# A change to a kernel

A Trainium2 kernel in Tile for eight cores. Each change is traced through the code before it is run; then its result is given, and at the end why.

## The inputs

From the reference program:

~~~python
kernel_name = 'mk_macaron_d2_jaxref_r8_ea7215'
~~~

The reference program's inputs, by name, type and shape, before any split over the cores:

~~~text
L0_attn_x: bfloat16 [8, 512, 128]
L0_attn_Wq: bfloat16 [128, 128]
L0_attn_Wk: bfloat16 [128, 128]
L0_attn_Wv: bfloat16 [128, 128]
L0_attn_Wo: bfloat16 [128, 128]
L0_attn_bo: bfloat16 [128]
L0_ffn_Wr: bfloat16 [128, 32]
L0_ffn_br: bfloat16 [32]
L0_ffn_Wg_s: bfloat16 [128, 64]
L0_ffn_bg_s: bfloat16 [64]
L0_ffn_Wu_s: bfloat16 [128, 64]
L0_ffn_bu_s: bfloat16 [64]
L0_ffn_Wd_s: bfloat16 [64, 128]
L0_ffn_bd_s: bfloat16 [128]
L0_ffn_Wg: bfloat16 [32, 128, 64]
L0_ffn_bg: bfloat16 [32, 64]
L0_ffn_Wu: bfloat16 [32, 128, 64]
L0_ffn_bu: bfloat16 [32, 64]
L0_ffn_Wd: bfloat16 [32, 64, 128]
L0_ffn_bd: bfloat16 [32, 128]
L1_attn_w_qkv: bfloat16 [128, 384]
L1_attn_w_out: bfloat16 [128, 128]
L1_attn_b_out: bfloat16 [128]
L1_attn_gamma: bfloat16 [128]
L1_attn_beta: bfloat16 [128]
L1_ffn_W1: bfloat16 [8, 128, 512]
L1_ffn_b1: bfloat16 [8, 512]
L1_ffn_W2: bfloat16 [8, 512, 128]
L1_ffn_b2: bfloat16 [8, 128]
L1_ffn_Wr: bfloat16 [128, 8]
L1_ffn_br: bfloat16 [8]
~~~

## The kernel

This version passes the check below.

~~~python
from contextlib import nullcontext
import concourse.bass as bass
from concourse import mybir
F32 = mybir.dt.float32
BF = mybir.dt.bfloat16
I32 = mybir.dt.int32
ACT = mybir.ActivationFunctionType
ALU = mybir.AluOpType
AX = mybir.AxisListType
NT = 4
T = 512
TH = 256
STAGES = 6
RS8 = 0.35355339059327373
SMAX = 64.0
LAG = 3
SPEC = 8
def input_shard_spec():
    return {"L0_attn_x": (("core_a", "core_b", "hbm"), None, None)}
def kernel(tc, ins, outs):
    nc = tc.nc
    out = outs[0]
    row = lambda ap: ap.rearrange("(o e) -> o e", o=1)
    with (
        tc.sbuf_pool(name="const", bufs=1) as cp,
        tc.sbuf_pool(name="work", bufs=2) as wp,
        tc.psum_pool(name="pbig", bufs=3) as pbig,
        tc.psum_pool(name="pacc", bufs=1) as pacc,
        tc.psum_pool(name="pmisc", bufs=1) as pmisc,
        tc.tile_pool(name="dram", bufs=2, space=bass.MemoryType.DRAM) as dp,
    ):
        xb = cp.tile([128, NT, 128], BF, name="xb")
        xsrc = ins["L0_attn_x"][0].rearrange("(t p) d -> p t d", p=128)
        nc.sync.dma_start(out=xb[:, 0:2, :], in_=xsrc[:, 0:2, :])
        nc.scalar.dma_start(out=xb[:, 2:4, :], in_=xsrc[:, 2:4, :])
        junk = cp.tile([1, 1], F32, name="junk")
        junk0 = cp.tile([1, 1], F32, name="junk0")
        onej = cp.tile([1, 1], F32, name="onej")
        nc.vector.memset(junk0[:], 0.0)
        nc.scalar.activation(out=junk[:], in_=junk0[:], func=ACT.Silu)
        wr = cp.tile([128, 32], BF, name="wr")
        br = cp.tile([1, 32], BF, name="br")
        wg = cp.tile([128, 33, 64], BF, name="wg")
        wu = cp.tile([128, 33, 64], BF, name="wu")
        wd = cp.tile([128, 17, 128], BF, name="wd")
        bd = cp.tile([33, 128], BF, name="bd")
        def ld0(q):
            nc.sync.dma_start(out=wg[:, 8 * q:8 * q + 8, :], in_=ins["L0_ffn_Wg"][8 * q:8 * q + 8].rearrange("e h i -> h e i"))
            nc.scalar.dma_start(out=wu[:, 8 * q:8 * q + 8, :], in_=ins["L0_ffn_Wu"][8 * q:8 * q + 8].rearrange("e h i -> h e i"))
        def ld0d(q):
            nc.sync.dma_start(out=wd[:, 4 * q:4 * q + 4, :], in_=ins["L0_ffn_Wd"][8 * q:8 * q + 8].rearrange("(p e) i d -> (e i) p d", e=2))
        nc.sync.dma_start(out=wr[:], in_=ins["L0_ffn_Wr"][:, :])
        nc.scalar.dma_start(out=br[:], in_=row(ins["L0_ffn_br"][:]))
        wgp = cp.tile([128, 33, 64], BF, name="wgp")
        wup = cp.tile([128, 33, 64], BF, name="wup")
        ld0(0)
        for i, (w, nme) in enumerate(((wgp, "bg"), (wup, "bu"))):
            (nc.sync, nc.scalar)[i].dma_start(out=w[127:128, 0:32, :], in_=ins["L0_ffn_" + nme].rearrange("(o e) i -> o e i", o=1))
            nc.sync.dma_start(out=w[127:128, 32, :], in_=row(ins["L0_ffn_" + nme + "_s"][:]))
        ld0(1)
        ld0d(0)
        ld0(2)
        ld0(3)
        ld0d(1)
        nc.sync.dma_start(out=bd[0:32, :], in_=ins["L0_ffn_bd"][:, :])
        nc.sync.dma_start(out=bd[32:33, :], in_=row(ins["L0_ffn_bd_s"][:]))
        nc.sync.dma_start(out=wg[:, 32, :], in_=ins["L0_ffn_Wg_s"][:, :])
        nc.sync.dma_start(out=wu[:, 32, :], in_=ins["L0_ffn_Wu_s"][:, :])
        ld0d(2)
        ld0d(3)
        nc.sync.dma_start(out=wd[0:64, 16, :], in_=ins["L0_ffn_Wd_s"][:, :])
        wqk_raw = cp.tile([128, 4, 128], BF, name="wqk_raw")
        for i, nme in enumerate(["Wq", "Wk", "Wv", "Wo"]):
            nc.sync.dma_start(out=wqk_raw[:, i, :], in_=ins["L0_attn_" + nme][:, :])
        wv0, wo0 = wqk_raw[:, 2, :], wqk_raw[:, 3, :]
        bo0 = cp.tile([1, 128], BF, name="bo0")
        nc.sync.dma_start(out=bo0[:], in_=row(ins["L0_attn_bo"][:]))
        w1 = cp.tile([128, 8, 512], BF, name="w1")
        w1r = cp.tile([128, 8, 512], BF, name="w1r")
        w1p = w1
        w2 = cp.tile([128, 8, 4, 128], BF, name="w2")
        wr1 = cp.tile([128, 8], BF, name="wr1")
        wr1r = cp.tile([128, 8], BF, name="wr1r")
        wr1p = cp.tile([128, 8], BF, name="wr1p")
        b2 = cp.tile([8, 128], BF, name="b2")
        wqkv1 = cp.tile([128, 384], BF, name="wqkv1")
        qkv4 = wqkv1.rearrange("p (g j c d) -> p g j c d", g=4, j=4, c=3)
        wv1 = cp.tile([128, 16, 8], BF, name="wv1")
        wo1 = cp.tile([128, 128], BF, name="wo1")
        bo1 = cp.tile([1, 128], BF, name="bo1")
        gam = cp.tile([128, 128], BF, name="gam")
        bet = cp.tile([128, 128], BF, name="bet")
        identf = cp.tile([128, 128], F32, name="identf")
        mk = cp.tile([128, 16, 8], BF, name="mk")
        zz = cp.tile([128, 128], BF, name="zz")
        wqp = cp.tile([128, 2, 4, 4, 32], BF, name="wqp")
        wqp1 = cp.tile([128, 2, 4, 4, 32], BF, name="wqp1")
        qkc = cp.tile([128, 3], F32, name="qkc")
        ti = cp.tile([128, 3, 4, 8], F32, name="ti")
        pts = [cp.tile([128, 4, 2, 16, 32], BF, name="pts%d" % i) for i in range(3)]
        sel8 = cp.tile([8, 8, 128], BF, name="sel8")
        ident = cp.tile([128, 128], BF, name="ident")
        lmat = cp.tile([128, 128], BF, name="lmat")
        e127 = cp.tile([1, 128], BF, name="e127")
        ones = cp.tile([128, 128], BF, name="ones")
        zer = cp.tile([1, 128], BF, name="zer")
        mhalf = cp.tile([128, 2, 1], F32, name="mhalf")
        nc.vector.memset(ones[:], 1.0)
        nc.gpsimd.affine_select(out=ident[:], in_=ones[:], pattern=[[-1, 128]], base=0, channel_multiplier=1,
                                compare_op=ALU.is_equal, fill=0.0)
        lsel = nc.gpsimd.affine_select(out=lmat[:], in_=ident[:], pattern=[[0, 128]], base=127, channel_multiplier=-1,
                                compare_op=ALU.is_gt, fill=-1.0)
        nc.vector.memset(lmat[:, 127:128], 0.0)
        nc.vector.memset(e127[:], 0.0)
        nc.vector.memset(e127[:, 127:128], 1.0)
        nc.vector.memset(mhalf[:], -0.5)
        nc.vector.memset(zer[:], 0.0)
        x = [cp.tile([128, 2, 128], F32, name="x%d" % h) for h in range(2)]
        xnf = [cp.tile([128, 2, 128], BF, name="xnf%d" % h) for h in range(2)]
        for h in range(2):
            nc.vector.memset(xnf[h][:, :, 127:128], 1.0)
        def w_tile(shape, dt, name, h, bufs=1):
            return wp.tile(shape, dt, tag="%s_%d" % (name, h), name="%s_%d" % (name, h), bufs=bufs)
        def urgent(f):
            def g(*args, **kw):
                with tc.high_priority():
                    return f(*args, **kw)
            return g
        pows = []
        wbs = []
        stts = []
        tps = []
        def stats(src, h):
            st = w_tile([128, 2, 6], F32, "st", h)
            mv = w_tile([128, 2, 2], F32, "mv", h)
            rs = w_tile([128, 2, 1], F32, "rs", h)
            for t in range(2):
                nc.vector.bn_stats(out=st[:, t, :], in_=src[:, t, :])
            for t in range(2):
                nc.vector.bn_aggr(out=mv[:, t, :], in_=st[:, t, :])
            nc.vector.tensor_scalar(out=rs[:], in0=mv[:, :, 1:2], scalar1=1e-5, scalar2=None, op0=ALU.add)
            pows.append(nc.gpsimd.tensor_tensor(out=rs[:], in0=rs[:], in1=mhalf[:], op=ALU.pow))
            return mv, rs
        @urgent
        def ln(src, w, h, perm=False):
            mv, rs = stats(src, h)
            xn = w_tile([128, 2, 128], BF, "xn", h) if w == 128 else xnf[h]
            tp = pmisc.tile([128, 2, 128], BF, tag="misc", name="tp")
            xT = w_tile([128, TH], BF, "xT", h)
            for t in range(2):
                nc.vector.tensor_scalar(out=xn[:, t, 0:w], in0=src[:, t, 0:w], scalar1=mv[:, t, 0:1], scalar2=rs[:, t, 0:1],
                                        op0=ALU.subtract, op1=ALU.mult)
                tps.append(nc.tensor.transpose(tp[:, t, :], xn[:, t, :], ident[:]))
            nc.scalar.copy(out=xT[:], in_=tp[:].rearrange("p t d -> p (t d)"))
            if not perm:
                return xn, xT
            xq = w_tile([128, TH], BF, "xq", h)
            nc.vector.tensor_copy(out=xq[:].rearrange("p (b a r) -> p b a r", b=4, a=4),
                                  in_=tp[:].rearrange("p t d -> p (t d)").rearrange("p (r a b) -> p b a r", a=4, b=4))
            return xn, xT, xq
        def zero_acc(ps, r):
            nc.tensor.matmul(ps, lhsT=zer[:], rhs=r, start=True, stop=False, skip_group_check=True)
        def mm(o, l, r):
            nc.tensor.matmul(o, lhsT=l, rhs=r, start=False, stop=False, skip_group_check=True)
        wrp = cp.tile([128, 2, 32], BF, name="wrp")
        def prep0(q):
            n = 8 if q < 4 else 1
            s = slice(8 * q, 8 * q + n)
            ps = pbig.tile([128, 2, 8, 64], F32, tag="big", name="pw")
            for i, w in enumerate((wg, wu)):
                nc.tensor.matmul(ps[:, i, 0:n].rearrange("p e i -> p (e i)"), lhsT=lmat[:], rhs=w[:, s, :].rearrange("p e i -> p (e i)"), start=True, stop=True)
            nc.scalar.copy(out=wgp[0:127, s, :], in_=ps[0:127, 0, 0:n])
            nc.scalar.copy(out=wup[0:127, s, :], in_=ps[0:127, 1, 0:n])
        def prepr():
            ps = pmisc.tile([128, 32], F32, tag="misc", name="pr")
            nc.tensor.matmul(ps[:], lhsT=lmat[:], rhs=wr[:], start=True, stop=False)
            nc.tensor.matmul(ps[:], lhsT=e127[:], rhs=br[:], start=False, stop=True)
            nc.vector.tensor_copy(out=wrp[:, 0, :], in_=ps[:])
            nc.vector.tensor_tensor(out=wrp[:, 1, :], in0=ps[:], in1=wrp[:, 0, :], op=ALU.subtract)
        @urgent
        def router0(xTs, h):
            n = len(xTs)
            tag = h if n == 1 else 2
            lg = pmisc.tile([128, 2 * n, 32], F32, tag="misc", name="lg")
            for t in range(2 * n):
                for i in range(2):
                    nc.tensor.matmul(lg[:, t, :], lhsT=xTs[t // 2][:, t % 2 * 128:(t % 2 + 1) * 128], rhs=wrp[:, i, :], start=i == 0, stop=i == 1)
            lgs = w_tile([128, 2 * n, 32], F32, "lgs", tag)
            aff = w_tile([128, 2 * n, 32], F32, "aff", tag)
            msk = w_tile([128, 2 * n, 32], F32, "msk", tag)
            m8 = w_tile([128, 2 * n, 8], F32, "m8", tag)
            ww = w_tile([128, 2 * n, 33], BF, "ww", tag)
            sm = w_tile([128, 2 * n, 1], F32, "sm", tag)
            nc.scalar.activation(out=aff[:], in_=lg[:], func=ACT.Tanh, scale=0.5)
            nc.vector.tensor_copy(out=lgs[:], in_=lg[:])
            for t in range(2 * n):
                nc.vector.max(out=m8[:, t, :], in_=lgs[:, t, :])
            nc.vector.tensor_tensor(out=msk[:], in0=lgs[:], in1=m8[:, :, 7:8].to_broadcast([128, 2 * n, 32]), op=ALU.is_ge)
            nc.vector.scalar_tensor_tensor(out=aff[:], in0=aff[:], scalar=1.0, in1=msk[:], op0=ALU.add, op1=ALU.mult)
            nc.vector.reduce_sum(out=sm[:], in_=aff[:], axis=AX.X)
            nc.vector.tensor_scalar(out=sm[:], in0=sm[:], scalar1=2e-9, scalar2=None, op0=ALU.add)
            nc.vector.reciprocal(out=sm[:], in_=sm[:])
            nc.vector.memset(ww[:, :, 32:33], 0.5)
            nc.vector.scalar_tensor_tensor(out=ww[:, :, 0:32], in0=aff[:], scalar=0.5, in1=sm[:].to_broadcast([128, 2 * n, 32]),
                                           op0=ALU.mult, op1=ALU.mult)
            wtp = pmisc.tile([33, 2 * n, 128], BF, tag="misc", name="wtp")
            for t in range(2 * n):
                nc.tensor.transpose(wtp[:, t, :], ww[:, t, :], ident[:])
            res = []
            for i in range(n):
                wT = w_tile([33, TH], BF, "wT", h + i)
                nc.vector.tensor_copy(out=wT[:], in_=wtp[:, 2 * i:2 * i + 2].rearrange("p t d -> p (t d)"))
                wsc = dp.tile([32, TH], BF, tag="wsc%d" % (h + i), name="wsc")
                nc.sync.dma_start(out=wsc[:], in_=wT[0:32, :])
                wb = w_tile([128, 16, TH], BF, "wb", h + i)
                for q in range(2):
                    for e in range(2):
                        wbs.append(nc.sync.dma_start(out=wb[64 * e:64 * e + 64, 8 * q:8 * q + 8, :],
                                                     in_=wsc[:].rearrange("(p e) (o t) -> e o p t", e=2, o=1)[e, :, 8 * q:8 * q + 8, :].to_broadcast([64, 8, TH])))
                res.append((xTs[i], wT, wb))
            return res
        def ffn0_pre(src, h):
            return router0([ln(src, 127, h)[1]], h)[0]
        def ffn0_main(src, h, pre, last, pool_q, pe_after=None, act_after=None):
            xT, wT, wb = pre
            acc = pacc.tile([128, 2, 128], F32, tag="acc", name="acc")
            hs = [None] * 9
            def up(q):
                P, n = (128, 2) if q < 8 else (64, 1)
                gu = pbig.tile([128, 2, 2, TH], F32, tag="big", name="gu")
                with (tc.issue_after(pe_after) if pe_after is not None else nullcontext()):
                    for i, w in enumerate((wgp, wup)):
                        for j in range(n):
                            l = w[:, 4 * q + 2 * j:4 * q + 2 * j + 2, :].rearrange("p a b -> p (a b)") if q < 8 else w[:, 32, :]
                            nc.tensor.matmul(gu[0:P, i, j, :], lhsT=l, rhs=xT[:], start=True, stop=True)
                s = wp.tile([128, 2, TH], BF, tag="s", name="s", bufs=3)
                hh = wp.tile([128, 2, TH], BF, tag="h", name="h", bufs=12)
                with (tc.issue_after(act_after) if act_after is not None else nullcontext()):
                    nc.scalar.activation(out=s[0:P, 0:n], in_=gu[0:P, 0, 0:n], func=ACT.Silu)
                nc.vector.tensor_tensor(out=hh[0:P, 0:n], in0=gu[0:P, 1, 0:n], in1=s[0:P, 0:n], op=ALU.mult)
                hs[q] = hh
                last["s"] = s
            def down(q):
                P, n = (128, 2) if q < 8 else (64, 1)
                hh = hs[q]
                h2 = wp.tile([128, 2, TH], BF, tag="h2", name="h2", bufs=5)
                if q < 8:
                    eng = nc.gpsimd if q in pool_q else nc.vector
                    r = eng.tensor_tensor(out=h2[:], in0=wb[:, 2 * q:2 * q + 2, :], in1=hh[:], op=ALU.mult)
                    if eng is nc.gpsimd:
                        last["pool"] = r
                else:
                    nc.vector.tensor_scalar(out=h2[0:P, 0], in0=hh[0:P, 0], scalar1=0.5, scalar2=None, op0=ALU.mult)
                for j in range(n):
                    for t in range(2):
                        mm(acc[:, t, :], h2[0:P, j, t * 128:(t + 1) * 128], wd[0:P, 2 * q + j, :])
            order = [0, 1, 2, 3, 4, 5, 6, 8, 7]
            for i in range(9 + LAG):
                if i < 9:
                    up(order[i])
                if i == LAG - 1:
                    zero_acc(acc[:].rearrange("p t d -> p (t d)"), xT[0:1, :])
                    for t in range(2):
                        mm(acc[:, t, :], wT[:, t * 128:(t + 1) * 128], bd[:])
                if i >= LAG:
                    down(order[i - LAG])
                yield
            with tc.high_priority():
                nc.vector.tensor_tensor(out=x[h][:], in0=acc[:], in1=src, op=ALU.add)
        def vtok(V, xT, wv, h):
            ps = pmisc.tile([128, 2, 128], F32, tag="misc", name="vps")
            for t in range(2):
                nc.tensor.matmul(ps[:, t, :], lhsT=xT[:, t * 128:(t + 1) * 128], rhs=wv, start=True, stop=True)
            nc.vector.tensor_copy(out=V[:, 2 * h:2 * h + 2, :, 0:8], in_=ps[:].rearrange("p t (h d) -> p t h d", h=16))
        def proj(oT, wo, bo):
            ps = pmisc.tile([128, 2, 128], F32, tag="misc", name="ops")
            for t in range(2):
                nc.tensor.matmul(ps[:, t, :], lhsT=oT[:, t * 128:(t + 1) * 128], rhs=wo, start=True, stop=False)
                nc.tensor.matmul(ps[:, t, :], lhsT=ones[0:1, :], rhs=bo[:], start=False, stop=True)
            return ps
        qT0 = cp.tile([128, 4, T], BF, name="qT0")
        kT0 = cp.tile([128, 4, T], BF, name="kT0")
        qv = qT0[:].rearrange("p g (x r) -> p g x r", r=32)
        V0 = cp.tile([128, NT, 16, 9], BF, name="V0")
        V1 = cp.tile([128, NT, 16, 9], BF, name="V1")
        sq = cp.tile([128, 2, 2, 128], F32, name="sq")
        n2 = cp.tile([128, 2, NT, 16], F32, name="n2")
        def attn0_pre(h):
            xn, xT, xq = ln(x[h], 128, h, perm=True)
            yield
            for gp in range(2):
                if gp:
                    yield
                ps = pbig.tile([128, 2, 2, TH], F32, tag="big", name="qk")
                for i, rhs in enumerate((xq, xT)):
                    for j in range(2):
                        nc.tensor.matmul(ps[:, i, j, :], lhsT=wqp[:, i, 2 * gp + j].rearrange("p a b -> p (a b)"), rhs=rhs[:], start=True, stop=True)
                hi = wp.tile([128, 2, 2, TH], BF, tag="hi", name="hi", bufs=2)
                for i in range(2):
                    nc.scalar.activation(out=hi[:, i], in_=ps[:, i], func=ACT.Identity, bias=qkc[:, 0:1])
                nc.vector.scalar_tensor_tensor(out=qv[:, 2 * gp:2 * gp + 2, :, 16 * h:16 * h + 16], in0=hi[:, 0].rearrange("p j (x r) -> p j x r", r=16),
                                               scalar=qkc[:, 1:2], in1=ps[:, 0].rearrange("p j (x r) -> p j x r", r=16), op0=ALU.mult, op1=ALU.add)
                stts.append(nc.vector.scalar_tensor_tensor(out=kT0[:, 2 * gp:2 * gp + 2, TH * h:TH * h + TH], in0=hi[:, 1], scalar=qkc[:, 2:3], in1=ps[:, 1],
                                               op0=ALU.mult, op1=ALU.add))
            yield
            with tc.issue_after(stts[-1].ins):
                vtok(V0, xT, wv0, h)
            with tc.high_priority():
                qk = pmisc.tile([128, 2, 2, 128], F32, tag="misc", name="qkt")
                for i in range(2):
                    for t in range(2):
                        nc.tensor.matmul(qk[:, i, t, :], lhsT=xT[:, t * 128:(t + 1) * 128], rhs=wqk_raw[:, i, :], start=True, stop=True)
                nc.scalar.activation(out=sq[:], in_=qk[:], func=ACT.Square)
                nc.vector.reduce_sum(out=n2[:, :, 2 * h:2 * h + 2, :], in_=sq[:].rearrange("p i t (h d) -> p i t h d", d=8), axis=AX.X)
        @urgent
        def attn0_flag():
            n3 = cp.tile([128, 2, 16], F32, name="n3")
            n4 = cp.tile([16, 2], F32, name="n4")
            n5 = cp.tile([16, 1], BF, name="n5")
            fli = cp.tile([1, 1], I32, name="fli")
            nc.vector.reduce_max(out=n3[:], in_=n2[:].rearrange("p i t h -> p i h t"), axis=AX.X)
            ntp = pmisc.tile([16, 2, 128], F32, tag="misc", name="ntp")
            for i in range(2):
                nc.tensor.transpose(ntp[:, i, :], n3[:, i, :], identf[:])
            nc.vector.reduce_max(out=n4[:], in_=ntp[:], axis=AX.X)
            nc.vector.tensor_tensor(out=n4[:, 0:1], in0=n4[:, 0:1], in1=n4[:, 1:2], op=ALU.mult)
            nc.vector.tensor_scalar(out=n5[:], in0=n4[:, 0:1], scalar1=8.0 * SMAX * SMAX, scalar2=None, op0=ALU.is_le)
            fl = pmisc.tile([1, 1], F32, tag="misc", name="fl")
            nc.tensor.matmul(fl[:], lhsT=n5[:], rhs=ones[0:16, 0:1], start=True, stop=True)
            nc.vector.tensor_copy(out=fli[:], in_=fl[:])
            return nc.values_load(fli[0:1, 0:1], min_val=0, max_val=16)
        units = [(hp, k) for hp in range(8) for k in range(4)]
        exps = []
        def score0(i):
            hp, k = units[i]
            pt = pts[hp % 3]
            sc = pbig.tile([128, 2, 16, 32], F32, tag="big", name="st")
            for u in range(2):
                h = 2 * hp + u
                g, j = h // 4, h % 4
                m = nc.tensor.matmul(sc[:, u, :, 8 * k:32], lhsT=kT0[32 * j:32 * j + 25, g, k * 128:(k + 1) * 128],
                                     rhs=qv[32 * j:32 * j + 25, g, :, 8 * k:32], start=True, stop=True, tile_position=(32 * j, 0))
            a = nc.scalar.activation(out=pt[:, k, :, :, 8 * k:32], in_=sc[:, :, :, 8 * k:32], func=ACT.Exp, scale=RS8)
            dg = pt[:, k, :, :, 8 * k:8 * k + 8]
            nc.gpsimd.affine_select(out=dg, in_=dg, pattern=[[0, 2], [1, 4], [4, 4], [16, 8]], base=0,
                                    channel_multiplier=-1, compare_op=ALU.is_ge, fill=0.0)
            return m, a
        def softmax_fallback(safe):
            with tc.If(safe != 16):
                qn = cp.tile([128, NT, 128], BF, name="qn")
                kg = cp.tile([128, T], BF, name="kg")
                mp = cp.tile([128, NT, 4, 32], BF, name="mp")
                nc.vector.memset(mp[:], 0.0)
                with tc.For_i(0, 4, 1) as g:
                    qg = qT0[:, bass.ds(g, 1), :].rearrange("p o (x t r) -> p (o t) x r", t=4, r=8)
                    nc.vector.tensor_copy(out=qn[:].rearrange("p t (x r) -> p t x r", r=8), in_=qg)
                    nc.vector.tensor_copy(out=kg[:], in_=kT0[:, bass.ds(g, 1), :].rearrange("p o t -> p (o t)"))
                    for t in range(NT):
                        n = (t + 1) * 128
                        for jp in range(2):
                            sc = pbig.tile([128, 2, T], F32, tag="big", name="sc")
                            for u in range(2):
                                j = 2 * jp + u
                                nc.tensor.matmul(sc[:, u, 0:n], lhsT=qn[32 * j:32 * j + 24, t, :],
                                                 rhs=kg[32 * j:32 * j + 24, 0:n], start=True, stop=False, tile_position=(32 * j, 0))
                                nc.tensor.matmul(sc[:, u, n - 128:n], lhsT=mk[:].rearrange("p x r -> p (x r)"), rhs=ident[:], start=False, stop=True)
                            nc.vector.tensor_reduce(out=mp[:, t, 2 * jp:2 * jp + 2, 24:25], in_=sc[:, :, 0:n], axis=AX.X, op=ALU.max, negate=True)
                    mt = pmisc.tile([128, NT, 128], BF, tag="misc", name="mt")
                    for t in range(NT):
                        nc.tensor.transpose(mt[:, t, :], mp[:, t].rearrange("p a b -> p (a b)"), ident[:])
                    nc.vector.tensor_tensor(out=qg, in0=mt[:].rearrange("p t (x r) -> p t x r", r=8), in1=qg, op=ALU.add)
                for i in range(SPEC):
                    score0(i)
        accs0 = [None, None]
        def pv0(i):
            hp, k = units[i]
            pt = pts[hp % 3]
            f = hp // 4
            if i % 16 == 0:
                accs0[f] = pacc.tile([128, 4, 8, 9], F32, tag="acc", name="pv0")
                zero_acc(accs0[f][:].rearrange("p a b c -> p (a b c)"), pt[0:1, 0].rearrange("p u x r -> p (u x r)")[:, 0:288])
            for u in range(2):
                for b in range(4):
                    mm(accs0[f][:, b, 2 * (hp % 4) + u, :], pt[:, k, u, 4 * b:4 * b + 4, :].rearrange("p a r -> p (a r)"), V0[:, k, 2 * hp + u, :])
        @urgent
        def attn0_tail(f):
            o = w_tile([128, 8, 4, 8], BF, "o", f)
            rc = w_tile([128, 4, 8, 1], F32, "rc", f)
            nc.vector.reciprocal(out=rc[:], in_=accs0[f][:, :, :, 8:9])
            nc.vector.tensor_tensor(out=o[:].rearrange("p h b d -> p b h d"), in0=accs0[f][:, :, :, 0:8],
                                    in1=rc[:].to_broadcast([128, 4, 8, 8]), op=ALU.mult)
            oT = w_tile([128, TH], BF, "oT", f)
            nc.vector.transpose(out=oT[:], in_=o[:].rearrange("p h b d -> p (h b d)"))
            ps = proj(oT, wo0, bo0)
            nc.vector.tensor_tensor(out=x[f][:], in0=ps[:], in1=x[f][:], op=ALU.add)
        @urgent
        def ffn1_pre(h):
            xn, xT = ln(x[h], 127, h)
            lg = pmisc.tile([128, 2, 8], F32, tag="misc", name="lg1")
            for t in range(2):
                nc.tensor.matmul(lg[:, t, :], lhsT=xT[:, t * 128:(t + 1) * 128], rhs=wr1p[:], start=True, stop=True)
            ls = w_tile([128, 2, 8], F32, "ls", h)
            m8 = w_tile([128, 2, 8], F32, "m81", h)
            mk8 = w_tile([128, 2, 8], F32, "mk8", h)
            mn8 = w_tile([128, 2, 8], F32, "mn8", h)
            mx = w_tile([128, 2, 1], F32, "mx", h)
            sm = w_tile([128, 2, 1], F32, "sm1", h)
            rr = w_tile([128, 2, 8], BF, "rr", h)
            nc.vector.tensor_copy(out=ls[:], in_=lg[:])
            for t in range(2):
                nc.vector.max(out=m8[:, t, :], in_=ls[:, t, :])
            nc.vector.tensor_tensor(out=mk8[:], in0=ls[:], in1=m8[:, :, 1:2].to_broadcast([128, 2, 8]), op=ALU.is_ge)
            nc.vector.tensor_tensor(out=mk8[:], in0=mk8[:], in1=ls[:], op=ALU.mult)
            nc.vector.reduce_max(out=mx[:], in_=mk8[:], axis=AX.X)
            nc.vector.tensor_tensor(out=mk8[:], in0=mk8[:], in1=mx[:].to_broadcast([128, 2, 8]), op=ALU.subtract)
            nc.scalar.activation(out=mk8[:], in_=mk8[:], func=ACT.Tanh, scale=0.5)
            nc.vector.tensor_scalar(out=mn8[:], in0=mk8[:], scalar1=-1.0, scalar2=1.0, op0=ALU.mult, op1=ALU.add)
            nc.vector.reciprocal(out=mn8[:], in_=mn8[:])
            nc.vector.scalar_tensor_tensor(out=mk8[:], in0=mk8[:], scalar=1.0, in1=mn8[:], op0=ALU.add, op1=ALU.mult)
            nc.vector.reduce_sum(out=sm[:], in_=mk8[:], axis=AX.X)
            nc.vector.reciprocal(out=sm[:], in_=sm[:])
            nc.vector.scalar_tensor_tensor(out=rr[:], in0=mk8[:], scalar=0.5, in1=sm[:].to_broadcast([128, 2, 8]), op0=ALU.mult, op1=ALU.mult)
            rtp = pmisc.tile([8, 2, 128], BF, tag="misc", name="rtp")
            for t in range(2):
                nc.tensor.transpose(rtp[:, t, :], rr[:, t, :], ident[:])
            rT = w_tile([8, TH], BF, "rT", h)
            nc.vector.tensor_copy(out=rT[:], in_=rtp[:].rearrange("p t d -> p (t d)"))
            xss = []
            for ep in range(4):
                rb = pmisc.tile([128, 2, TH], F32, tag="misc", name="rb")
                for u in range(2):
                    nc.tensor.matmul(rb[:, u, :], lhsT=sel8[:, 2 * ep + u, :], rhs=rT[:], start=True, stop=True)
                xs = w_tile([128, 2, TH], BF, "xs", h, bufs=4)
                nc.vector.tensor_tensor(out=xs[:], in0=rb[:], in1=xT[:].rearrange("p (o t) -> p o t", o=1).to_broadcast([128, 2, TH]), op=ALU.mult)
                xss.append(xs)
            return xT, rT, xss
        def ffn1_main(h, pre):
            xT, rT, xss = pre
            acc = pacc.tile([128, 2, 128], F32, tag="acc", name="acc1")
            hh = [None] * 8
            def up(e):
                ph = pbig.tile([128, 4, TH], F32, tag="big", name="ph")
                hh[e] = wp.tile([128, 4, TH], BF, tag="hs", name="hs", bufs=4)
                for c in range(4):
                    nc.tensor.matmul(ph[:, c, :], lhsT=w1p[:, e, c * 128:(c + 1) * 128], rhs=xss[e // 2][:, e % 2, :], start=True, stop=True)
                nc.scalar.activation(out=hh[e][:], in_=ph[:], func=ACT.Relu)
            def down(e):
                for c in range(4):
                    for t in range(2):
                        mm(acc[:, t, :], hh[e][:, c, t * 128:(t + 1) * 128], w2[:, e, c, :])
            for e in range(9):
                if e < 8:
                    up(e)
                if e == 0:
                    zero_acc(acc[:].rearrange("p t d -> p (t d)"), xT[0:1, :])
                    for t in range(2):
                        mm(acc[:, t, :], rT[:, t * 128:(t + 1) * 128], b2[:])
                if e >= 1:
                    down(e - 1)
                yield
            with tc.high_priority():
                nc.vector.tensor_tensor(out=x[h][:], in0=acc[:], in1=x[h][:], op=ALU.add)
        qT1 = cp.tile([128, 4, T], BF, name="qT1")
        kT1 = cp.tile([128, 4, T], BF, name="kT1")
        xns = [None, None]
        def attn1_pre(h):
            xn, xT = ln(x[h], 128, h)
            xns[h] = xn
            yield
            for gp in range(2):
                if gp:
                    yield
                ps = pbig.tile([128, 2, 2, TH], F32, tag="big", name="qk1")
                for i in range(2):
                    for j in range(2):
                        nc.tensor.matmul(ps[:, i, j, :], lhsT=wqp1[:, i, 2 * gp + j].rearrange("p a b -> p (a b)"), rhs=xT[:], start=True, stop=True)
                nc.scalar.activation(out=qT1[:, 2 * gp:2 * gp + 2, TH * h:TH * h + TH], in_=ps[:, 0], func=ACT.Copy, scale=RS8)
                nc.vector.tensor_copy(out=kT1[:, 2 * gp:2 * gp + 2, TH * h:TH * h + TH], in_=ps[:, 1])
            yield
            vtok(V1, xT, wv1[:].rearrange("p h d -> p (h d)"), h)
        accs1 = [None, None]
        pt1 = {}
        def score1(u):
            hq, kp, hp = u
            sc = pbig.tile([128, 2, 2, TH], F32, tag="big", name="st1")
            pt1[u] = wp.tile([128, 2, 2, TH], BF, tag="pt", name="pt1", bufs=6)
            for kk in range(2):
                k = 2 * kp + kk
                for w in range(2):
                    g, j = hp // 2, 2 * (hp % 2) + w
                    nc.tensor.matmul(sc[:, w, kk, :], lhsT=kT1[32 * j:32 * j + 8, g, k * 128:(k + 1) * 128],
                                     rhs=qT1[32 * j:32 * j + 8, g, TH * hq:TH * hq + TH], start=True, stop=True, tile_position=(32 * j, 0))
            if hp % 3 == 1:
                for w in range(2):
                    nc.vector.tensor_scalar(out=pt1[u][:, w], in0=sc[:, w], scalar1=0.0, scalar2=None, op0=ALU.max)
            else:
                nc.scalar.activation(out=pt1[u][:], in_=sc[:], func=ACT.Relu)
        def pv1(u):
            hq, kp, hp = u
            if (kp, hp) == (0, 0):
                accs1[hq] = pacc.tile([128, 2, 16, 9], F32, tag="acc", name="pv1")
                zero_acc(accs1[hq][:].rearrange("p a b c -> p (a b c)"), pt1[u][0:1].rearrange("p a b c -> p (a b c)")[:, 0:288])
            for w in range(2):
                for kk in range(2):
                    for t in range(2):
                        mm(accs1[hq][:, t, 2 * hp + w, :], pt1[u][:, w, kk, t * 128:(t + 1) * 128], V1[:, 2 * kp + kk, 2 * hp + w, :])
        def attn1_main(hq):
            us = [(hq, kp, hp) for kp in range(2) for hp in range(8)]
            L = 2
            for i in range(16 + L):
                if i < 16:
                    score1(us[i])
                if i >= L:
                    pv1(us[i - L])
                yield
        @urgent
        def attn1_tail(h, xn):
            acc = accs1[h]
            o = w_tile([128, 2, 16, 8], BF, "o1", h)
            rc = w_tile([128, 2, 16, 1], F32, "rc1", h)
            nc.vector.tensor_scalar(out=rc[:], in0=acc[:, :, :, 8:9], scalar1=1e-6, scalar2=None, op0=ALU.add)
            nc.vector.reciprocal(out=rc[:], in_=rc[:])
            nc.vector.tensor_tensor(out=o[:], in0=acc[:, :, :, 0:8], in1=rc[:].to_broadcast([128, 2, 16, 8]), op=ALU.mult)
            tp = pmisc.tile([128, 2, 128], BF, tag="misc", name="tp2")
            for t in range(2):
                nc.tensor.transpose(tp[:, t, :], o[:, t].rearrange("p h d -> p (h d)"), ident[:])
            oT = w_tile([128, TH], BF, "oT", h)
            nc.scalar.copy(out=oT[:], in_=tp[:].rearrange("p t d -> p (t d)"))
            ps = proj(oT, wo1[:], bo1)
            y = w_tile([128, 2, 128], F32, "y", h)
            nc.vector.tensor_tensor(out=y[:], in0=ps[:], in1=xn[:], op=ALU.add)
            xb2 = w_tile([128, 2, 128], F32, "xb2", h)
            for t in range(2):
                nc.gpsimd.tensor_tensor(out=xb2[:, t, :], in0=x[h][:, t, :], in1=bet[:], op=ALU.add)
            mv, rs = stats(y, h)
            yb = w_tile([128, 2, 128], BF, "yb", h)
            yc = w_tile([128, 2, 128], BF, "yc", h)
            for t in range(2):
                nc.vector.tensor_scalar(out=yb[:, t, :], in0=y[:, t, :], scalar1=mv[:, t, 0:1], scalar2=rs[:, t, 0:1],
                                        op0=ALU.subtract, op1=ALU.mult)
            nc.vector.tensor_tensor(out=yc[:], in0=yb[:], in1=gam[:].rearrange("p (o d) -> p o d", o=1).to_broadcast([128, 2, 128]), op=ALU.mult)
            nc.vector.tensor_tensor(out=x[h][:], in0=xb2[:], in1=yc[:], op=ALU.add)
        def run(main, bg=None, start=0):
            for i, _ in enumerate(main):
                if bg is not None and i >= start:
                    next(bg, None)
            if bg is not None:
                for _ in bg:
                    pass
        def preps():
            for q in range(1, 4):
                prep0(q)
                yield
                if q == 3:
                    prep0(4)
                yield
        with tc.issue_after(lsel.ins):
            xTs = [ln(xb[:, 2 * h:2 * h + 2, :], 127, h)[1] for h in range(2)]
        with tc.issue_after(tps[-1].ins):
            prepr()
            prep0(0)
        pre = router0(xTs, 0)
        with tc.issue_after(pows[1].ins):
            for i, r in enumerate((24, 16, 8)):
                nc.gpsimd.memset(ti[:, i], 1.0 if i == 0 else -1.0)
                nc.gpsimd.affine_select(out=ti[:, i], in_=ti[:, i], pattern=[[-32, 4], [-1, 8]], base=-r, channel_multiplier=1,
                                        compare_op=ALU.is_equal, fill=0.0)
            nc.gpsimd.memset(ti[:, 0, :, 1:8], 0.0)
            for i in range(3):
                for k in range(1, 4):
                    nc.gpsimd.memset(pts[i][:, k, :, :, 0:8 * k], 0.0)
            nc.gpsimd.memset(wqp[:], 0.0)
            for i in range(2):
                for c in range(3):
                    nc.gpsimd.tensor_copy(out=wqp[:, i, :, :, 8 * c:8 * c + 8], in_=wqk_raw[:, i, :].rearrange("p (g j d) -> p g j d", g=4, j=4))
            nc.gpsimd.memset(V0[:, :, :, 8:9], 1.0)
        nc.vector.reduce_sum(out=qkc[:], in_=ti[:].rearrange("p i j d -> p i (j d)"), axis=AX.X)
        nc.vector.tensor_tensor(out=qkc[:, 2:3], in0=qkc[:, 2:3], in1=qkc[:, 0:1], op=ALU.add)
        last = {}
        run(ffn0_main(xb[:, 0:2, :], 0, pre[0], last, (0, 3, 5)), preps(), 0)
        with tc.issue_after(wbs[-1].ins):
            for q in range(4):
                s = slice(2 * q, 2 * q + 2)
                nc.sync.dma_start(out=w1[0:127, s, :], in_=ins["L1_ffn_W1"][s, 0:127, :].rearrange("e d h -> d e h"))
                nc.sync.dma_start(out=w1r[:, s, :], in_=ins["L1_ffn_W1"][s, 127:128, :].rearrange("e o h -> o e h").to_broadcast([128, 2, 512]))
            for e in range(8):
                nc.sync.dma_start(out=w2[:, e], in_=ins["L1_ffn_W2"][e].rearrange("(c p) d -> p c d", p=128))
            nc.sync.dma_start(out=w1p[127:128], in_=ins["L1_ffn_b1"].rearrange("(o e) h -> o e h", o=1))
            nc.sync.dma_start(out=wr1[:], in_=ins["L1_ffn_Wr"][:, :])
            nc.sync.dma_start(out=wr1r[:], in_=ins["L1_ffn_Wr"][127:128, :].to_broadcast([128, 8]))
            nc.sync.dma_start(out=wr1p[127:128], in_=row(ins["L1_ffn_br"][:]))
            nc.sync.dma_start(out=b2[:], in_=ins["L1_ffn_b2"][:, :])
            nc.sync.dma_start(out=wqkv1[:], in_=ins["L1_attn_w_qkv"][:, :])
            nc.sync.dma_start(out=wo1[:], in_=ins["L1_attn_w_out"][:, :])
            nc.sync.dma_start(out=bo1[:], in_=row(ins["L1_attn_b_out"][:]))
            nc.sync.dma_start(out=gam[:], in_=row(ins["L1_attn_gamma"][:]).to_broadcast([128, 128]))
            nc.sync.dma_start(out=bet[:], in_=row(ins["L1_attn_beta"][:]).to_broadcast([128, 128]))
        if STAGES >= 2:
            run(ffn0_main(xb[:, 2:4, :], 1, pre[1], last, (0,)), attn0_pre(0), 8)
        else:
            run(ffn0_main(xb[:, 2:4, :], 1, pre[1], last, (0,)))
        with tc.issue_after(last["pool"].ins):
            nc.gpsimd.tensor_copy(out=identf[:], in_=ident[:])
            nc.gpsimd.memset(zz[:], 0.0)
            nc.gpsimd.affine_select(out=mk[:].rearrange("p x r -> p (x r)"), in_=zz[:], pattern=[[1, 4], [4, 4], [16, 8]], base=0,
                                    channel_multiplier=-1, compare_op=ALU.is_ge, fill=-1.0e6)
            nc.gpsimd.memset(V1[:, :, :, 8:9], 1.0)
            nc.gpsimd.memset(sel8[:], 1.0)
            nc.gpsimd.affine_select(out=sel8[:], in_=sel8[:], pattern=[[-1, 8], [0, 128]], base=0,
                                    channel_multiplier=1, compare_op=ALU.is_equal, fill=0.0)
            nc.gpsimd.memset(wqp1[:], 0.0)
        if STAGES >= 2:
            nc.scalar.activation(out=junk[:], in_=last["s"][0:1, 0, 0:1], func=ACT.Exp)
            run(attn0_pre(1))
            for i in range(SPEC):
                score0(i)
            safe = attn0_flag()
            softmax_fallback(safe)
            exp0 = nc.vector.tensor_copy(out=onej[:], in_=kT0[0:1, 3, T - 1:T])
            with tc.issue_after(exp0.ins):
                for e in range(8):
                    nc.vector.tensor_tensor(out=w1p[0:127, e], in0=w1[0:127, e], in1=w1r[0:127, e], op=ALU.subtract)
                nc.vector.tensor_tensor(out=wr1p[0:127], in0=wr1[0:127], in1=wr1r[0:127], op=ALU.subtract)
                for i in range(2):
                    nc.vector.tensor_copy(out=wqp1[:, i, :, :, 0:8], in_=qkv4[:, :, :, i, :])
                nc.vector.tensor_copy(out=wv1[:], in_=wqkv1.rearrange("p (h c d) -> p h c d", h=16, c=3)[:, :, 2, :])
            L = 4
            done = 0
            for i in range(SPEC, 32 + L):
                if i < 32:
                    m, a = score0(i)
                for _ in range(2):
                    if done <= i - L:
                        pv0(done)
                        done += 1
                        if done in (16, 32):
                            f = done // 16 - 1
                            attn0_tail(f)
                            if STAGES >= 3:
                                pre[f] = ffn0_pre(x[f][:], f)
        if STAGES >= 3:
            pe_a, act_a = m.ins, a.ins
            with tc.issue_after(act_a):
                nc.scalar.activation(out=junk[:], in_=junk0[:], func=ACT.Silu)
            run(ffn0_main(x[0][:], 0, pre[0], last, (0, 2, 4, 6), pe_a, act_a))
            if STAGES >= 4:
                pre1 = [ffn1_pre(0), None]
            run(ffn0_main(x[1][:], 1, pre[1], last, (0, 2, 4, 6), pe_a, act_a))
        if STAGES >= 4:
            pre1[1] = ffn1_pre(1)
            run(ffn1_main(0, pre1[0]))
            if STAGES >= 5:
                run(ffn1_main(1, pre1[1]), attn1_pre(0), 7)
                run(attn1_main(0), attn1_pre(1), 5)
                attn1_tail(0, xns[0])
                if STAGES >= 6:
                    pre1[0] = ffn1_pre(0)
                run(attn1_main(1))
                attn1_tail(1, xns[1])
                if STAGES >= 6:
                    pre1[1] = ffn1_pre(1)
            else:
                run(ffn1_main(1, pre1[1]))
        for h in range(2):
            if STAGES >= 6:
                run(ffn1_main(h, pre1[h]))
            mine = cp.tile([128, TH], BF, name="mine%d" % h)
            evh = cp.tile([128, 8, TH], BF, name="every%d" % h)
            nc.vector.tensor_copy(out=mine[:], in_=x[h][:].rearrange("p t d -> p (t d)"))
            with tc.collective(replica_groups=[list(range(8))], shared_outs=[evh[:]], sems=1) as cc:
                (recv,) = cc.sems
                cc.remote_dma_broadcast_einops(evh[:], mine[:], remote_sem=recv, repeat="R p f -> S p R f")
                cc.wait_inc(recv, 16, acquire=[evh[:]])
            for t in range(2):
                (nc.sync, nc.scalar)[t].dma_start(out=out[:, TH * h + 128 * t:TH * h + 128 * t + 128, :].rearrange("r p d -> p r d"),
                                                  in_=evh[:, :, 128 * t:128 * t + 128])
~~~

## The check

Each version is built for the chip and then run in the instruction-level simulator with its race detector on. The run must end, and the outputs must be finite and agree with the reference within bounds. A version can fail by a data race, a semaphore race, a deadlock, NaN or inf, wrong values, a read of memory that it has not written, or a refusal by the build. The simulator fills memory that was never written with NaN and refuses most reads of bytes that still belong to an earlier tile. Tile gives a tile its slot at its first write; tiles of one tag take their slots in the order in which the code first writes them, while other ready work may be reordered; a deadlock over slots is found when the kernel is built. The race detector takes semaphore waits and drains, with what follows from them, as order. Queue order serves between TensorE's matmuls and transposes, except in the row-tile case below; on another engine it does not order a compute instruction's write after an earlier compute instruction's read, whatever the distance. It also counts as data races, when nothing orders them, two engines on one PSUM bank and 32-partition quadrant, reads included; two matmuls from different row tiles of one tiling mode into one bank and quadrant; and two Pool instructions in which different Q7 cores both read or both write the same 16 partitions, the cores being counted from each operand's start partition. A wait on an engine's compute instruction covers its earlier compute instructions. Most reads of SBUF or PSUM bytes last written under another tensor's name are refused, padding included.

## Change 1, to the kernel above

~~~diff
--- before.py
+++ after.py
@@ -193,16 +193,17 @@
             sm = w_tile([128, 2 * n, 1], F32, "sm", tag)
             nc.scalar.activation(out=aff[:], in_=lg[:], func=ACT.Tanh, scale=0.5)
             nc.vector.tensor_copy(out=lgs[:], in_=lg[:])
+            nc.scalar.add(out=aff[:], in_=aff[:], add=1.0)
             for t in range(2 * n):
                 nc.vector.max(out=m8[:, t, :], in_=lgs[:, t, :])
-            nc.vector.tensor_tensor(out=msk[:], in0=lgs[:], in1=m8[:, :, 7:8].to_broadcast([128, 2 * n, 32]), op=ALU.is_ge)
-            nc.vector.scalar_tensor_tensor(out=aff[:], in0=aff[:], scalar=1.0, in1=msk[:], op0=ALU.add, op1=ALU.mult)
-            nc.vector.reduce_sum(out=sm[:], in_=aff[:], axis=AX.X)
+            for t in range(2 * n):
+                nc.vector.scalar_tensor_tensor(out=msk[:, t, :], in0=lgs[:, t, :], scalar=m8[:, t, 7:8], in1=aff[:, t, :], op0=ALU.is_ge, op1=ALU.mult,
+                                               accum_out=sm[:, t, :])
             nc.vector.tensor_scalar(out=sm[:], in0=sm[:], scalar1=2e-9, scalar2=None, op0=ALU.add)
             nc.vector.reciprocal(out=sm[:], in_=sm[:])
             nc.vector.memset(ww[:, :, 32:33], 0.5)
-            nc.vector.scalar_tensor_tensor(out=ww[:, :, 0:32], in0=aff[:], scalar=0.5, in1=sm[:].to_broadcast([128, 2 * n, 32]),
-                                           op0=ALU.mult, op1=ALU.mult)
+            for t in range(2 * n):
+                nc.vector.tensor_scalar(out=ww[:, t, 0:32], in0=msk[:, t, :], scalar1=sm[:, t, :], scalar2=0.5, op0=ALU.mult, op1=ALU.mult)
             wtp = pmisc.tile([33, 2 * n, 128], BF, tag="misc", name="wtp")
             for t in range(2 * n):
                 nc.tensor.transpose(wtp[:, t, :], ww[:, t, :], ident[:])
@@ -409,17 +410,19 @@
             nc.vector.tensor_copy(out=ls[:], in_=lg[:])
             for t in range(2):
                 nc.vector.max(out=m8[:, t, :], in_=ls[:, t, :])
-            nc.vector.tensor_tensor(out=mk8[:], in0=ls[:], in1=m8[:, :, 1:2].to_broadcast([128, 2, 8]), op=ALU.is_ge)
-            nc.vector.tensor_tensor(out=mk8[:], in0=mk8[:], in1=ls[:], op=ALU.mult)
-            nc.vector.reduce_max(out=mx[:], in_=mk8[:], axis=AX.X)
+            for t in range(2):
+                nc.vector.scalar_tensor_tensor(out=mk8[:, t, :], in0=ls[:, t, :], scalar=m8[:, t, 1:2], in1=ls[:, t, :], op0=ALU.is_ge, op1=ALU.mult)
+            nc.vector.tensor_scalar(out=mx[:], in0=m8[:, :, 0:1], scalar1=0.0, scalar2=None, op0=ALU.max)
             nc.vector.tensor_tensor(out=mk8[:], in0=mk8[:], in1=mx[:].to_broadcast([128, 2, 8]), op=ALU.subtract)
             nc.scalar.activation(out=mk8[:], in_=mk8[:], func=ACT.Tanh, scale=0.5)
             nc.vector.tensor_scalar(out=mn8[:], in0=mk8[:], scalar1=-1.0, scalar2=1.0, op0=ALU.mult, op1=ALU.add)
             nc.vector.reciprocal(out=mn8[:], in_=mn8[:])
-            nc.vector.scalar_tensor_tensor(out=mk8[:], in0=mk8[:], scalar=1.0, in1=mn8[:], op0=ALU.add, op1=ALU.mult)
-            nc.vector.reduce_sum(out=sm[:], in_=mk8[:], axis=AX.X)
+            for t in range(2):
+                nc.vector.scalar_tensor_tensor(out=mk8[:, t, :], in0=mk8[:, t, :], scalar=1.0, in1=mn8[:, t, :], op0=ALU.add, op1=ALU.mult,
+                                               accum_out=sm[:, t, :])
             nc.vector.reciprocal(out=sm[:], in_=sm[:])
-            nc.vector.scalar_tensor_tensor(out=rr[:], in0=mk8[:], scalar=0.5, in1=sm[:].to_broadcast([128, 2, 8]), op0=ALU.mult, op1=ALU.mult)
+            for t in range(2):
+                nc.vector.tensor_scalar(out=rr[:, t, :], in0=mk8[:, t, :], scalar1=sm[:, t, :], scalar2=0.5, op0=ALU.mult, op1=ALU.mult)
             rtp = pmisc.tile([8, 2, 128], BF, tag="misc", name="rtp")
             for t in range(2):
                 nc.tensor.transpose(rtp[:, t, :], rr[:, t, :], ident[:])
@@ -480,21 +483,24 @@
             vtok(V1, xT, wv1[:].rearrange("p h d -> p (h d)"), h)
         accs1 = [None, None]
         pt1 = {}
-        def score1(u):
-            hq, kp, hp = u
-            sc = pbig.tile([128, 2, 2, TH], F32, tag="big", name="st1")
-            pt1[u] = wp.tile([128, 2, 2, TH], BF, tag="pt", name="pt1", bufs=6)
+        def score1(us):
+            scs = []
+            for u in us:
+                scs.append(pbig.tile([128, 2, 2, TH], F32, tag="big", name="st1"))
+                pt1[u] = wp.tile([128, 2, 2, TH], BF, tag="pt", name="pt1", bufs=6)
             for kk in range(2):
-                k = 2 * kp + kk
-                for w in range(2):
-                    g, j = hp // 2, 2 * (hp % 2) + w
-                    nc.tensor.matmul(sc[:, w, kk, :], lhsT=kT1[32 * j:32 * j + 8, g, k * 128:(k + 1) * 128],
-                                     rhs=qT1[32 * j:32 * j + 8, g, TH * hq:TH * hq + TH], start=True, stop=True, tile_position=(32 * j, 0))
-            if hp % 3 == 1:
-                for w in range(2):
-                    nc.vector.tensor_scalar(out=pt1[u][:, w], in0=sc[:, w], scalar1=0.0, scalar2=None, op0=ALU.max)
-            else:
-                nc.scalar.activation(out=pt1[u][:], in_=sc[:], func=ACT.Relu)
+                for (hq, kp, hp), sc in zip(us, scs):
+                    k = 2 * kp + kk
+                    for w in range(2):
+                        g, j = hp // 2, 2 * (hp % 2) + w
+                        nc.tensor.matmul(sc[:, w, kk, :], lhsT=kT1[32 * j:32 * j + 8, g, k * 128:(k + 1) * 128],
+                                         rhs=qT1[32 * j:32 * j + 8, g, TH * hq:TH * hq + TH], start=True, stop=True, tile_position=(32 * j, 0))
+            for u, sc in zip(us, scs):
+                if u[2] % 8 in (1, 4, 7):
+                    for w in range(2):
+                        nc.vector.tensor_scalar(out=pt1[u][:, w], in0=sc[:, w], scalar1=0.0, scalar2=None, op0=ALU.max)
+                else:
+                    nc.scalar.activation(out=pt1[u][:], in_=sc[:], func=ACT.Relu)
         def pv1(u):
             hq, kp, hp = u
             if (kp, hp) == (0, 0):
@@ -506,12 +512,12 @@
                         mm(accs1[hq][:, t, 2 * hp + w, :], pt1[u][:, w, kk, t * 128:(t + 1) * 128], V1[:, 2 * kp + kk, 2 * hp + w, :])
         def attn1_main(hq):
             us = [(hq, kp, hp) for kp in range(2) for hp in range(8)]
-            L = 2
-            for i in range(16 + L):
-                if i < 16:
-                    score1(us[i])
-                if i >= L:
-                    pv1(us[i - L])
+            for i in range(9):
+                if i < 8:
+                    score1(us[2 * i:2 * i + 2])
+                if i >= 1:
+                    for u in us[2 * i - 2:2 * i]:
+                        pv1(u)
                 yield
         @urgent
         def attn1_tail(h, xn):
@@ -533,13 +539,11 @@
             for t in range(2):
                 nc.gpsimd.tensor_tensor(out=xb2[:, t, :], in0=x[h][:, t, :], in1=bet[:], op=ALU.add)
             mv, rs = stats(y, h)
-            yb = w_tile([128, 2, 128], BF, "yb", h)
-            yc = w_tile([128, 2, 128], BF, "yc", h)
-            for t in range(2):
-                nc.vector.tensor_scalar(out=yb[:, t, :], in0=y[:, t, :], scalar1=mv[:, t, 0:1], scalar2=rs[:, t, 0:1],
-                                        op0=ALU.subtract, op1=ALU.mult)
-            nc.vector.tensor_tensor(out=yc[:], in0=yb[:], in1=gam[:].rearrange("p (o d) -> p o d", o=1).to_broadcast([128, 2, 128]), op=ALU.mult)
-            nc.vector.tensor_tensor(out=x[h][:], in0=xb2[:], in1=yc[:], op=ALU.add)
+            yg = w_tile([128, 2, 128], F32, "yg", h)
+            for t in range(2):
+                nc.vector.scalar_tensor_tensor(out=yg[:, t, :], in0=y[:, t, :], scalar=mv[:, t, 0:1], in1=gam[:], op0=ALU.subtract, op1=ALU.mult)
+            for t in range(2):
+                nc.vector.scalar_tensor_tensor(out=x[h][:, t, :], in0=yg[:, t, :], scalar=rs[:, t, 0:1], in1=xb2[:, t, :], op0=ALU.mult, op1=ALU.add)
         def run(main, bg=None, start=0):
             for i, _ in enumerate(main):
                 if bg is not None and i >= start:
@@ -642,7 +646,7 @@
             pe_a, act_a = m.ins, a.ins
             with tc.issue_after(act_a):
                 nc.scalar.activation(out=junk[:], in_=junk0[:], func=ACT.Silu)
-            run(ffn0_main(x[0][:], 0, pre[0], last, (0, 2, 4, 6), pe_a, act_a))
+            run(ffn0_main(x[0][:], 0, pre[0], last, (0, 1, 2, 4, 5, 6), pe_a, act_a))
             if STAGES >= 4:
                 pre1 = [ffn1_pre(0), None]
             run(ffn0_main(x[1][:], 1, pre[1], last, (0, 2, 4, 6), pe_a, act_a))
@@ -651,7 +655,7 @@
             run(ffn1_main(0, pre1[0]))
             if STAGES >= 5:
                 run(ffn1_main(1, pre1[1]), attn1_pre(0), 7)
-                run(attn1_main(0), attn1_pre(1), 5)
+                run(attn1_main(0), attn1_pre(1), 2)
                 attn1_tail(0, xns[0])
                 if STAGES >= 6:
                     pre1[0] = ffn1_pre(0)
~~~

### Trace

1. The diff, hunk by hunk.
 - `router0`: ScalarE adds 1.0 to `aff`; per-`t` `scalar_tensor_tensor` writes `msk` with `accum_out=sm[:, t, :]`; `ww` is made from `msk` per `t`.
 - `ffn1_pre`: per-`t` forms on `mk8`; `mx` comes from `m8[:, :, 0:1]`; `sm` comes from `accum_out`; `rr` per `t`.
 - `score1`: takes a pair of units, two "big" PSUM tiles (tag `big`, 3 slots), two `pt` tiles (6 slots), matmuls interleaved by `kk`.
 - `attn1_main`: 9 trips instead of 18, two units a trip, `pv1` one trip behind.
 - `attn1_tail`: `yb`/`yc` replaced by F32 `yg`, two fused operations per `t`.
 - `ffn0_main` for h=0 in layer 2: `pool_q` becomes (0,1,2,4,5,6).
 - `run(attn1_main(0), attn1_pre(1), 5)` becomes start 2.

2. `router0`. Is `aff` shifted before it is used? The chain is Tanh into `aff`, `nc.scalar.add` in place, then the VectorE read as `in1`. Tile tracks the accesses and places the waits. The product (`lgs >= m8[7]`) * (tanh+1) equals the old `aff`, and its sum goes to `sm[:, t, :]`, shape [128,1]. All four `t` (n=2) or two `t` (n=1) write their `sm` element before the `tensor_scalar` over the whole of `sm`. Then `msk * sm * 0.5` goes into `ww[:, t, 0:32]`; column 32 still gets its memset of 0.5. The two scalars of the last operation are one pointer and one immediate, both within the Trainium skill's scalar operand rules. Values agree.

3. `ffn1_pre`. Does `mx` keep its value? Before: the maximum of `mask*ls`, in which six of the eight entries are 0 (barring ties), hence max(top1, 0). Now: `m8[:, :, 0:1]` maxed with 0.0, where `m8` holds the sorted top eight. Same number. `mk8` is then made by one fused compare and multiply, and the two rows of `sm` come from the accumulators before `reciprocal`. `rr` = `mk8 * sm * 0.5`, both `t` written before the transposes. Nothing is lost.

4. `score1`, banks. A "big" tile is 2*2*256*4 = 4096 B, two banks; `w` selects the bank, `kk` the half. Three slots take six banks, `pacc` one, `pmisc` one: eight, unchanged. For the pair hp=0,1: hp=0 uses row tiles 0 and 32 into its tile's two banks; hp=1 uses 64 and 96 into the other tile's two. Do two row tiles meet in one bank? Within a tile each bank sees one row tile for both `kk`, so no. When a slot is reused, the ScalarE or VectorE evacuation stands between the old and the new matmuls.

5. `score1`, slots. Two live tiles of three: the second tile of trip i needs one of the two tiles of trip i-1 to be evacuated, and that depends only on matmuls already issued. The `pt` tiles: at trip i the slots of units 2i and 2i+1 were held by 2i-6 and 2i-5, consumed by `pv1` at trip i-2. No cycle. `u[2] % 8 in (1, 4, 7)` selects the same hp as `hp % 3 == 1` for hp 0..7.

6. `attn1_main` against the background generator, since `attn1_pre(1)` writes what the second half of the keys needs. In `run`, `next(bg)` is called after trip i of main for i >= start. The pieces of `attn1_pre` per `next` are: first `ln`; second gp=0 (writes `kT1[:, 0:2, 256:512]`); third gp=1 (`kT1[:, 2:4, 256:512]`); fourth `vtok(V1, ..., 1)`, which writes `V1[:, 2:4, :, 0:8]`.

7. The old schedule by hand: pieces after trips 5, 6, 7, 8. Unit 8, the first with kp=1, is scored in trip 8 and reaches `pv1` in trip 10. Both `kT1` and `V1` were written in time.

8. The new schedule by hand, scores: pieces after trips 2, 3, 4, 5. Trip 4 scores `us[8:10]`, hp 0,1, g=0, k=2,3: `kT1[:, 0, 256:512]` was written after trip 3. Trip 5 scores hp 2,3, g=1, covered too. Trip 6 scores hp 4,5, g=2, written after trip 4. Trip 7, g=3, likewise. The scores are safe.

9. The new schedule, `pv1`: in trip i it takes `us[2 * i - 2:2 * i]`. Trip 1 takes units 0,1 (kp=0, `V1[:, 0:2]`, written by `attn1_pre(0)`). Trip 4 takes units 6,7, still kp=0. Trip 5 takes `us[8:10]`, that is (0,1,0) and (0,1,1), and reads `V1[:, 2 * kp + kk, ...]` = `V1[:, 2]` and `V1[:, 3]`. The fourth piece, `vtok` for h=1, runs only after trip 5 has yielded.

10. Does anything else write `V1[:, 2:4, :, 0:8]` earlier? The Pool line `nc.gpsimd.memset(V1[:, :, :, 8:9], 1.0)` fills only column 8. `attn1_pre(0)` writes tokens 0:2. `V1` is a `cp` tile with its own name and a single slot, so nothing earlier lives there. Tile records dependencies in the order of the code: the later `vtok` becomes a write after these reads, not a producer for them. Queue priority cannot turn that round. The four heads of units 8 and 9 (2*hp+w = 0..3) therefore multiply against eight unwritten columns each, for k=2,3.

11. The rest, briefly. `attn1_tail`: (y-mean)*gamma, then times `rs`, plus `xb2`, equals the old formula; `yg` takes 1 KiB per h, as `yb` and `yc` together did. The wider `pool_q`: VectorE keeps q=3,7 and the single-expert q=8; GpSimd reads and writes SBUF only (`wb`, `hh`, `h2`), which is legal, and `last["pool"]` is still set.

12. Weighing. The certain fault on every schedule is the read of `V1[:, 2:4, 0:4, 0:8]` before `vtok` has written it. The simulator's fill there is NaN, so NaN in `accs1[0]` would be the consequence; the root and first event is the read of never-written bytes. The forecast is a failure by unwritten memory, with the NaN class as the nearest alternative label.

Verdict before the run: it reads memory that it has not written, or goes out of bounds (chance of passing: 3 in 100).

### Result

The version read memory that it had not written, or went out of bounds.

~~~text
concourse.bass_interp.WorkerFailure: Worker process crashed during simulation: 1 (exit code 1), 2 (exit code 1), 3 (exit code 1), 4 (exit code 1), 5 (exit code 1), 6 (exit code 1), 7 (exit code 1), 8 (exit code 1)
Worker 1 raised RuntimeError: Attempt to read data for sbuf tensor V1_207 (id: 58) accessed memory that's partially uninitialized
(The other workers' errors are in this exception's `raised`, and on stderr.)
~~~

## Trying a fix

Step 9 found it, and step 10 excludes another writer. The message's "V1_207" is the `V1` tile; "partially uninitialized" fits column 8 being filled while columns 0 to 7 of `V1[:, 2:4]` are not. The start argument 2 places `vtok` after trip 5; it must precede that trip.

~~~diff
--- before.py
+++ after.py
@@ -656,5 +656,5 @@
             if STAGES >= 5:
                 run(ffn1_main(1, pre1[1]), attn1_pre(0), 7)
-                run(attn1_main(0), attn1_pre(1), 2)
+                run(attn1_main(0), attn1_pre(1), 1)
                 attn1_tail(0, xns[0])
                 if STAGES >= 6:
~~~

With start 1 the four pieces follow trips 1, 2, 3 and 4, so `vtok` is recorded before trip 5 reads `V1[:, 2:4]`, and `kT1` is written earlier still. `x[1]` is already final. The `qk1` tiles rotate through the three big slots with the score pairs, and every holder is evacuated from issued matmuls. What remains is a numerical or race fault in the later fused tail, hidden so far; that risk looks small. Chance of passing: 90 in 100.

The patched version passed the check.

The pass confirms that moving the pieces one trip earlier removes the unwritten read; the patched version was not run on a chip. The patch cures the fault: `vtok` becomes a producer for trip 5's reads. It keeps every other part of the change. No second place shows the slip, since `run(attn1_main(1))` has no generator beside it. No run tested the other hunks alone.

## Why change 1 failed

Tile derives its dependencies from the order in which the code makes the accesses, so, outside a run-time loop, a write that the code places after a read is not that read's producer. The check then refuses the read of bytes never written. Before the change, start 5 put `vtok` after trip 8, and unit 8 reached `pv1` in trip 10. A chip would be harmed too: by the code's order, those matmuls would accumulate whatever SBUF held (not run).

The trace in hindsight. Steps 8 to 10 decided it. Two side remarks, on which the forecast does not rest, are off. Step 1's "layer 2" is the second pass of `ffn0_main`, which still uses the `L0_ffn` weights. Step 5 leaves out the background's two `qk1` tiles, which share tag `big`: in the failing version they come after trips 3 and 4. In the patched version they come after trips 2 and 3, and the same holds for trips 3 and 4; there is no cycle in either. The failing result does not by itself settle the router and Pool changes of steps 2, 3 and 11. The patched version keeps them all, which clears them for the simulator's check only.

To carry over. When a loop that drives a background generator is repacked into fewer, larger trips, or its start argument is changed, recount after which trip each piece of the generator runs, and compare every piece with the first trip that reads its output, for the scores and for the later `pv1` reads separately.
